# A change to a kernel

A Trainium2 kernel in raw Bass. Each change is traced through the code before it is run; then its result is given, and at the end why.

## The inputs

From the reference program:

~~~python
kernel_name = 'mk_adaln_d1_jaxref_r2_370ba4'
~~~

The reference program's inputs, by name, type and shape:

~~~text
L0_attn_x: float32 [8, 2048, 512]
L0_attn_time_decay: float32 [512]
L0_attn_time_first: float32 [512]
L0_attn_Wk: float32 [512, 512]
L0_attn_Wv: float32 [512, 512]
L0_attn_Wr: float32 [512, 512]
L0_attn_Wo: float32 [512, 512]
L0_attn_ln_gamma: float32 [512]
L0_attn_ln_beta: float32 [512]
L0_ffn_router_w0: float32 [512, 32]
L0_ffn_wg0: float32 [32, 512, 256]
L0_ffn_wu0: float32 [32, 512, 256]
L0_ffn_wd0: float32 [32, 256, 512]
L0_ffn_router_w1: float32 [512, 32]
L0_ffn_wg1: float32 [32, 512, 256]
L0_ffn_wu1: float32 [32, 512, 256]
L0_ffn_wd1: float32 [32, 256, 512]
L0_c: float32 [8, 512]
L0_wmod: float32 [512, 3072]
~~~

## The kernel

This version passes the check below. Parts that the changes do not touch are left out, as marked.

~~~python
from contextlib import ExitStack
import concourse.bass as bass
import concourse.mybir as mybir
P = 128
F32 = mybir.dt.float32
F32R = mybir.dt.float32r
BF16 = mybir.dt.bfloat16
U32 = mybir.dt.uint32
ALU = mybir.AluOpType
ACT = mybir.ActivationFunctionType
AX_X = mybir.AxisListType.X
EPS = 1e-5
TT = 512
TJ = TT // P
BANK = 512
NBANK = 8
CA1, SA, CB1, SB, GA, GBH = range(6)
# ... lines 18 to 20 left out
def wait(eng, sem, value):
    if isinstance(value, int) and value <= 0:
        return
    eng.wait_ge(sem, value)
def gate(eng, *waits):
    waits = [(sem, value if isinstance(value, int) else eng.to_reg(value)) for sem, value in waits]
    if not isinstance(waits[0][1], int):
        eng.wait_ge(waits[0][0], 1)
    for sem, value in waits:
        wait(eng, sem, value)
def cnt(b, s, per, k):
    if isinstance(b, int):
        return (4 * b + s) * per + k
    return b * (4 * per) + (s * per + k)
def dcnt(b, s, k=1):
    q = 16 * k
    if isinstance(b, int):
        return (2 * b + s // 2 + 1) * q
    return b * (2 * q) + (s // 2 + 1) * q
def jobs_of(s):
    first = (0, 4, 7, 10, 14)
    return range(first[s], first[s + 1])
JOBS = 14
SPLITS = 12
def jn(b, j, per, k):
    if isinstance(b, int):
# ... lines 47 to 53 stand in the diff
PARTS = ((0, 2048), (1024, 3072), (4096, 5120))
def build(nc, x, vec, wkvr, wo, rw, wex, cT, wmod, out):
    B, T, C = x.shape
    N = B * T
    KC = C // P
    STEPS = N // TT
    SPB = T // TT
    G, E = 2, rw.shape[1] // 2
    GE = G * E
    H = 256
    WROW = KC * 2 * H + (H // P) * C
    ROWS = GE * N // P
    TILES = 2 * N // P + E
    SLOTS = G * TILES
    COLS = -(-SLOTS // P)
    assert SPB == 4 and KC == 4 and C == BANK and TILES % 8 == 0 and N % P == 0 and E == B * 4
    assert GROUPS * SPB % NBANK == 0 and SPLITS == 3 * 4 and WROW == 3 * 1024
    xf = x.rearrange("b t c -> (b t) c")
    mod_d = nc.dram_tensor("mod_d", (B, 6 * C), F32, kind="Internal").ap()
    h2g_d = nc.dram_tensor("h2g_d", (N + P, 2 * C), F32, kind="Internal").ap()
    list_d = nc.dram_tensor("list_d", ((ROWS + 1) * P, 2), F32, kind="Internal").ap()
    wsp_d = nc.dram_tensor("wsp_d", (GE * P, 2 * WROW), F32, kind="Internal").ap()
    with ExitStack() as whole:
        ident = whole.enter_context(nc.sbuf_tensor("ident", [P, P], F32))
# ... lines 78 to 83 left out
def stage_a(nc, L):
    B, KC, GE, E, G, C = L["B"], L["KC"], L["GE"], L["E"], L["G"], L["C"]
    N, wex, out = L["N"], L["wex"], L["out"]
# ... lines 87 to 89 left out
    R = TJ * G
    with ExitStack() as ctx:
        def sb(name, shape, dt=F32):
            return ctx.enter_context(nc.sbuf_tensor(name, shape, dt))
        def sem(name):
            return nc.alloc_semaphore(name)
        xin = sb("xin", [P, 4, TJ, C])
        hb = sb("hb", [P, TJ, C])
        h2T = sb("h2T", [P, KC, TT])
        xTh = sb("xTh", [P, KC, TT], F32R)
        xTl = sb("xTl", [P, KC, TT], F32R)
        wTh = sb("wTh", [P, 3, KC, C], F32R)
        wTl = sb("wTl", [P, 3, KC, C], F32R)
        woh = sb("woh", [P, KC, C], F32R)
        wol = sb("wol", [P, KC, C], F32R)
        pw = sb("pw", [P, KC, TT])
        gs = sb("gs", [P, KC, 4])
        cs = sb("cs", [P, TT + 1])
        total = sb("total", [P, KC])
        kb = sb("kb", [P, TT])
        sg = sb("sg", [P, 2, TT])
        kv = sb("kv", [P, TT])
        wk = sb("wk", [P, TT])
        aa = sb("aa", [P, 2, TT])
# ... lines 114 to 126 stand in the diff
        nm = sb("nm", [P, R])
        d2 = sb("d2", [P, R])
        e2 = sb("e2", [P, R])
        den = sb("den", [P, R])
        hit = sb("hit", [P, 2, R, E])
        hits = sb("hits", [P, TJ, GE], BF16)
        qq = sb("qq", [P, TJ, GE])
        slf = sb("slf", [P, 2, R])
        mod = sb("mod", [P, 5, C])
        iota = sb("iota", [P, E])
        ones = sb("ones", [P, 1])
        tri = sb("tri", [P, P], BF16)
        oneb = sb("oneb", [P, P], BF16)
        bias = sb("bias", [P, 3, KC])
        tdc = sb("tdc", [P, KC])
        tfc = sb("tfc", [P, KC])
        gmc = sb("gmc", [P, KC])
        btc = sb("btc", [P, KC])
        half = sb("half", [P, TJ])
        stf, mvf, vaf, rsf = sb("stf", [P, TJ, 6]), sb("mvf", [P, TJ, 2]), sb("vaf", [P, TJ]), sb("rsf", [P, TJ])
        nmg = sb("nmg", [P, TJ])
        stg, mvg, vag, rsg = sb("stg", [P, TJ, 6]), sb("mvg", [P, TJ, 2]), sb("vag", [P, TJ]), sb("rsg", [P, TJ])
        stb, mvb, vab, rsb = sb("stb", [P, TJ, 6]), sb("mvb", [P, TJ, 2]), sb("vab", [P, TJ]), sb("rsb", [P, TJ])
        setup(nc, L, locals())
        x_in = [sem(f"x_in{i}") for i in range(4)]
        x1_out, h2_out, gb_out = sem("x1_out"), sem("h2_out"), sem("gb_out")
        modf_in, modb_in, ga_in = sem("modf_in"), sem("modb_in"), sem("ga_in")
        listed, zeroed = sem("listed"), sem("zeroed")
        stg_in, stg_out = sem("stg_in"), sem("stg_out")
        scattered = [sem("scattered0"), sem("scattered1")]
        proj_done = sem("proj_done")
        backT_done = sem("backT_done")
        logit_done = sem("logit_done")
        frontT_done = sem("frontT_done")
        out_done = sem("out_done")
        rank_done = sem("rank_done")
        k_biased = sem("k_biased")
        r_sig = sem("r_sig")
        s_hi = sem("s_hi")
        h2T_copied = sem("h2T_copied")
        lg_copied = sem("lg_copied")
        x_hi = sem("x_hi")
        stg_hi = sem("stg_hi")
        exped = sem("exped")
        z_ready = sem("z_ready")
        s_ready, s_split = sem("s_ready"), sem("s_split")
        f_rstd, g_rstd, b_rstd = sem("f_rstd"), sem("g_rstd"), sem("b_rstd")
        f_stats, f_aggr, f_var = sem("f_stats"), sem("f_aggr"), sem("f_var")
        h_half, h_ready = sem("h_half"), sem("h_ready")
        g_stats, g_aggr, g_var = sem("g_stats"), sem("g_aggr"), sem("g_var")
        g_nm = sem("g_nm")
        totaled = sem("totaled")
        x_split = sem("x_split")
        kv_ready, carry, wk_ready, scan = sem("kv_ready"), sem("carry"), sem("wk_ready"), sem("scan")
        wkv_ready = sem("wkv_ready")
        x1_ready = sem("x1_ready")
        b_stats, b_aggr, b_var = sem("b_stats"), sem("b_aggr"), sem("b_var")
        h2_half, h2_ready = sem("h2_half"), sem("h2_ready")
        top_max, top_idx = sem("top_max"), sem("top_idx")
        top_kept, idx_f, hit_ready, hits_ready = sem("top_kept"), sem("idx_f"), sem("hit_ready"), sem("hits_ready")
        rank_read, base_moved, at_hit, at_sum = sem("rank_read"), sem("base_moved"), sem("at_hit"), sem("at_sum")
        slot_ready, id_ready, w_ready = sem("slot_ready"), sem("id_ready"), sem("w_ready")
        wo_scaled, stg_lo = sem("wo_scaled"), sem("stg_lo")
# ... lines 190 to 196 left out
        def bank_free(pe, b, s, q):
            at = s * GROUPS + q - NBANK
            while isinstance(b, int) and at > -GROUPS and not worked(4 * b + at // GROUPS, at % GROUPS):
# ... lines 200 to 217 left out
        def _(sp):
            def load_x(b, s):
                row = (b * (4 * TT) + s * TT) if s < 4 else ((b + 1) % B) * (4 * TT) + (s - 4) * TT
                gate(sp, (x1_out, cnt(b, s - 4, 16, 16)), (h2_half, cnt(b, s - 4, 4, 4)))
                sp.dma_start(xin[:, s % 4], xf[bass.ds(row, TT), :].rearrange("(j p) c -> p j c", p=P)
                             ).then_inc(x_in[s % 4], 16)
            def store_x1(b, s):
                wait(sp, x1_ready, cnt(b, s, 4, 4))
                row = b * (4 * TT) + s * TT
                sp.dma_start(out[bass.ds(row, TT), :].rearrange("(j p) c -> p j c", p=P), xin[:, s % 4]
                             ).then_inc(x1_out, 16)
            def store_h2(b, s):
                wait(sp, h2_ready, cnt(b, s, 4, 4))
                row = b * (4 * TT) + s * TT
                sp.dma_start(h2g_d[bass.ds(row, TT), 0:C].rearrange("(j p) c -> p j c", p=P), h2[:]
                             ).then_inc(h2_out, 16)
            def spread_gate(b):
                sp.dma_start(h2g_d[bass.ds(b * (4 * TT), 4 * TT), C:2 * C],
                             mod_d[bass.ds(b, 1), GBH * C:(GBH + 1) * C].to_broadcast([4 * TT, C])
                             ).then_inc(gb_out, 16)
            def load_mod(b, first, n, sem_):
                sp.dma_start(mod[:, first:first + n, :].rearrange("p r c -> p (r c)"),
                             mod_d[bass.ds(b, 1), first * C:(first + n) * C].to_broadcast([P, n * C])
                             ).then_inc(sem_, 16)
            def split_at(b, j):
                e, part = (j - 2) // 3, (j - 2) % 3
                return bass.ds(b * (4 * P) + e * P, P), part
            def stage_out(b, j):
# ... lines 246 to 281 stand in the diff
            load_mod(0, CA1, 2, modf_in)
# ... lines 283 to 288 stand in the diff
            sp.dma_start(list_d[ROWS * P:(ROWS + 1) * P, :].rearrange("n c -> (n c)").unsqueeze(0),
                         pattern[0:1, 0:2 * P]).then_inc(listed, 16)
            zero = hit[:].rearrange("p k r e -> p (k r e)")
            for half in range(2):
                sp.dma_start(h2g_d[N:N + P, half * C:(half + 1) * C], zero).then_inc(zeroed, 16)
            sp.dma_start(out[N:N + P, :], zero).then_inc(zeroed, 16)
            for s in range(4):
                step(0, s, True)
            with sp.Fori(1, B) as b:
                for s in range(4):
                    step(b, s, False)
            store_x1(B, -1)
            store_h2(B, -1)
            stage_out(B - 1, JOBS - 1)
            sp.wait_ge(x1_out, 16 * 4 * B)
            sp.wait_ge(h2_out, 16 * 4 * B)
            sp.wait_ge(gb_out, 16 * B)
            sp.wait_ge(stg_out, 32 * SPLITS * B)
            for par in range(2):
# ... lines 308 to 313 stand in the diff
                nc.tensor.matmul(o, lh, rh, start=first, stop=False)
                nc.tensor.matmul(o, lh, rl, start=False, stop=False)
                return nc.tensor.matmul(o, ll, rh, start=False, stop=last)
            def project(b, s, dc, parts=(0, 1, 2)):
                d = slice(dc * P, (dc + 1) * P)
                for w in parts:
                    q = PROJ[dc][w]
                    bank_free(pe, b, s, q)
                    for k in range(KC):
                        if dc == 0 and w == 0:
                            pe.wait_ge(x_split, cnt(b, s, 4, k + 1))
                        last = split3(bank(s, q), wTh[:, w, k, d], wTl[:, w, k, d],
                                      xTh[:, k, :], xTl[:, k, :], k == 0, k == KC - 1)
                    last.then_inc(proj_done, 1)
            def back(b, s):
                pe.wait_ge(h2_ready, cnt(b, s - 1, 4, 4))
                for k in range(KC):
                    bank_free(pe, b, s, BACKT + k)
                    for j in range(TJ):
                        last = nc.tensor.transpose(bank(s, BACKT + k)[:, j * P:(j + 1) * P],
                                                   h2[:, j, k * P:(k + 1) * P], ident[:])
                    last.then_inc(backT_done, 1)
            def logits(b, s):
# ... lines 337 to 352 left out
            def output(b, s):
                pe.wait_ge(s_split, cnt(b, s - 1, 4, 4))
                if s == 1:
                    pe.wait_ge(stg_lo, jn(b, 1, 1, 1))
# ... lines 357 to 392 left out
                step(0, s, True)
            with pe.Fori(1, B) as b:
                for s in range(4):
                    step(b, s, False)
            output(B, 0)
            ranks(B, 0)
            back(B, 0)
            logits(B, 0)
            ranks(B, 1)
        @block.scalar
        def _(act):
            def chunk_k(b, s, dc):
                act.wait_ge(proj_done, cnt(b, s, 12, 3 * dc + 1))
                wait(act, kv_ready, cnt(b, s, 4, dc))
                nc.scalar.activation(kb[:], bank(s, PROJ[dc][0]), ACT.Identity,
                                     bias=bias[:, 0, dc:dc + 1]).then_inc(k_biased, 1)
            def chunk_r(b, s, dc):
                act.wait_ge(proj_done, cnt(b, s, 12, 3 * dc + 3))
                wait(act, s_split, cnt(b, s, 4, dc - 1))
                nc.scalar.activation(sg[:, dc % 2, :], bank(s, PROJ[dc][2]), ACT.Sigmoid,
                                     bias=bias[:, 2, dc:dc + 1]).then_inc(r_sig, 1)
            def hi(b, s, dc):
                act.wait_ge(s_ready, cnt(b, s, 4, dc + 1))
                wait(act, out_done, cnt(b, s - 1, 4, 4))
                nc.scalar.copy(sTh[:, dc, :], sg[:, dc % 2, :]).then_inc(s_hi, 1)
            def stage_hi(b, j):
                act.wait_ge(stg_in, jn(b, j, 16, 16))
                if j < 2:
                    act.wait_ge(wo_scaled, 2 * b + (j + 1))
# ... lines 422 to 435 stand in the diff
                    act.wait_ge(backT_done, cnt(b, s - 1, 4, k + 1))
                    wait(act, logit_done, cnt(b, s - 2, 1, 1))
                    if k == 0 and isinstance(b, int) and b == 0 and s == 1:
                        act.wait_ge(listed, 32)
                    nc.scalar.copy(h2T[:, k, :], bank(s, BACKT + k)).then_inc(h2T_copied, 1)
# ... lines 441 to 446 stand in the diff
                for j in range(TJ):
                    nc.scalar.activation(hb[:, j, :], hb[:, j, :], ACT.Identity,
                                         bias=nmg[:, j:j + 1], scale=rsg[:, j:j + 1]).then_inc(z_ready, 1)
            def front(b, s):
                for k in range(KC):
                    act.wait_ge(frontT_done, cnt(b, s + 1, 4, k + 1))
                    wait(act, proj_done, cnt(b, s, 12, 12))
                    nc.scalar.copy(xTh[:, k, :], bank(s, FRONTT + k)).then_inc(x_hi, 1)
            def step(b, s, first):
                back_too = not (first and s == 0)
# ... lines 457 to 466 stand in the diff
                chunk_k(b, s, 2)
                if back_too:
                    turned(b, s)
                hi(b, s, 1)
                stage_hi(b, jobs[1])
                chunk_r(b, s, 2)
                chunk_k(b, s, 3)
                if back_too:
                    logits(b, s)
                hi(b, s, 2)
                stage_hi(b, jobs[2])
                front(b, s)
                chunk_r(b, s, 3)
                hi(b, s, 3)
                for j in jobs[3:]:
                    stage_hi(b, j)
            normed(0, -1)
            front(0, -1)
            for s in range(4):
                step(0, s, True)
            with act.Fori(1, B) as b:
                for s in range(4):
                    step(b, s, False)
            soften(B, -2)
            turned(B, 0)
            logits(B, 0)
            soften(B, -1)
        @block.gpsimd
        def _(pool):
            def rstd(var_sem, var, per_done, rs, done, b, s):
                pool.wait_ge(var_sem, cnt(b, s, 1, 1))
                wait(pool, per_done, cnt(b, s - 1, 4, 4))
                nc.gpsimd.tensor_tensor(rs[:], var[:], half[:], ALU.pow).then_inc(done, 1)
            def receive(b, s, dc):
                pool.wait_ge(wkv_ready, cnt(b, s, 4, dc + 1))
                pool.wait_ge(r_sig, cnt(b, s, 4, dc + 1))
                nc.gpsimd.tensor_tensor(sg[:, dc % 2, :], sg[:, dc % 2, :], aa[:, dc % 2, :], ALU.mult
                                        ).then_inc(s_ready, 1)
            def scale_wo(b, j):
# ... lines 506 to 512 stand in the diff
                pool.wait_ge(stg_hi, jn(b, j, 1, 1))
# ... lines 514 to 521 stand in the diff
                nc.gpsimd.tensor_tensor(sTl[:, dc, :], sg[:, dc % 2, :], sTh[:, dc, :].bitcast(F32),
                                        ALU.subtract).then_inc(s_split, 1)
            def scatter(b, s, first, last):
                if first == 0:
                    if isinstance(b, int) and b == 0 and s == 0:
                        pool.wait_ge(listed, 32)
                    gate(pool, (slot_ready, cnt(b, s, 1, 1)), (w_ready, cnt(b, s, 2, 2)), (id_ready, cnt(b, s, 1, 1)))
                for i in range(first, last):
                    nc.gpsimd.indirect_dma_start(
                        out=list_d, out_offset=bass.IndirectOffsetOnAxis(ap=sidx[:, s % 2, i:i + 1], axis=0),
                        in_=pairs[:, s % 2, i, :], in_offset=None).then_inc(scattered[s % 2], 16)
            def step(b, s, first):
                old = not (first and s < 2)
                jobs = list(jobs_of(s))
                rstd(f_var, vaf, h_ready, rsf, f_rstd, b, s + 1)
# ... lines 537 to 555 stand in the diff
                receive(b, s, 2)
                if old:
                    scatter(b, s - 2, 10, 12)
                lo(b, s, 2)
                stage_lo(b, jobs[2])
                if old:
                    scatter(b, s - 2, 12, 16)
                receive(b, s, 3)
                lo(b, s, 3)
                for j in jobs[3:]:
                    stage_lo(b, j)
            rstd(f_var, vaf, h_ready, rsf, f_rstd, 0, 0)
            rstd(g_var, vag, z_ready, rsg, g_rstd, 0, 0)
            for s in range(4):
                step(0, s, True)
            with pool.Fori(1, B) as b:
                for s in range(4):
                    step(b, s, False)
            rstd(b_var, vab, h2_ready, rsb, b_rstd, B, -1)
            scatter(B, -2, 0, 16)
            scatter(B, -1, 0, 16)
            pool.wait_ge(scattered[0], 2 * B * 16 * 16)
            pool.wait_ge(scattered[1], 2 * B * 16 * 16)
        @block.vector
        def _(dve):
            V = nc.vector
            def norm_front(b, s, part):
                u = s % 4
                if part == 0:
                    dve.wait_ge(x_in[u], 16 * (b + s // 4 + 1) if isinstance(b, int) else b * 16 + (s // 4 + 1) * 16)
# ... lines 586 to 588 left out
                    for j in range(TJ):
                        gate(dve, (f_stats, cnt(b, s, 4, j + 1)),
# ... lines 591 to 594 left out
                    V.tensor_scalar(vaf[:], mvf[:, :, 1], EPS, None, ALU.add).then_inc(f_var, 1)
                elif part == 1:
                    if s % 4 == 0:
                        row = b + s // 4
                        dve.wait_ge(modf_in, 16 * (row + 1) if isinstance(b, int) else b * 16 + (s // 4 + 1) * 16)
                    wait(dve, frontT_done, cnt(b, s - 1, 4, 4))
                    for j in range(TJ):
                        V.scalar_tensor_tensor(out=hb[:, j, :], in0=xin[:, u, j, :], scalar=mvf[:, j, 0:1],
                                               in1=mod[:, CA1, :], op0=ALU.subtract, op1=ALU.mult).then_inc(h_half, 1)
                elif part == 2:
                    dve.wait_ge(f_rstd, cnt(b, s, 1, 1))
                    for j in range(TJ):
                        dve.wait_ge(h_half, cnt(b, s, 4, j + 1))
                        V.scalar_tensor_tensor(out=hb[:, j, :], in0=hb[:, j, :], scalar=rsf[:, j:j + 1],
                                               in1=mod[:, SA, :], op0=ALU.mult, op1=ALU.add).then_inc(h_ready, 1)
                    for j in range(TJ):
                        dve.wait_ge(h_ready, cnt(b, s, 4, j + 1))
                        wait(dve, g_aggr, cnt(b, s - 1, 4, 4))
                        V.bn_stats(stg[:, j, :], hb[:, j, :]).then_inc(g_stats, 1)
                    for j in range(TJ):
                        gate(dve, (g_stats, cnt(b, s, 4, j + 1)),
# ... lines 616 to 619 left out
                    V.tensor_scalar(vag[:], mvg[:, :, 1], EPS, None, ALU.add).then_inc(g_var, 1)
# ... lines 621 to 625 left out
            def split_x(b, s):
                for k in range(KC):
                    dve.wait_ge(x_hi, cnt(b, s + 1, 4, k + 1))
                    V.tensor_tensor(xTl[:, k, :], bank(s, FRONTT + k), xTh[:, k, :].bitcast(F32),
                                    ALU.subtract).then_inc(x_split, 1)
            def chunk(b, s, dc):
# ... lines 632 to 635 left out
                V.scalar_tensor_tensor(out=kv[:], in0=bank(s, PROJ[dc][1]), scalar=bias[:, 1, dc:dc + 1],
                                       in1=kb[:], op0=ALU.add, op1=ALU.mult).then_inc(kv_ready, 1)
# ... lines 638 to 649 left out
                V.tensor_tensor_scan(cs[:, 1:TT + 1], ones[:, 0:1].to_broadcast([P, TT]), wk[:],
                                     cs[:, 0:1], ALU.mult, ALU.add).then_inc(scan, 1)
# ... lines 652 to 654 left out
                V.scalar_tensor_tensor(out=aa[:, u, :], in0=kv[:], scalar=tfc[:, dc:dc + 1],
                                       in1=cs[:, 0:TT], op0=ALU.mult, op1=ALU.add).then_inc(wkv_ready, 1)
            def residual(b, s):
                u = s % 4
                for j in range(TJ):
                    dve.wait_ge(out_done, cnt(b, s, 4, j + 1))
                    V.tensor_tensor(xin[:, u, j, :], bank(s + 1, OUTP + j), xin[:, u, j, :],
                                    ALU.add).then_inc(x1_ready, 1)
# ... lines 663 to 665 left out
                for j in range(TJ):
                    gate(dve, (b_stats, cnt(b, s, 4, j + 1)),
# ... lines 668 to 671 left out
                V.tensor_scalar(vab[:], mvb[:, :, 1], EPS, None, ALU.add).then_inc(b_var, 1)
            def modulate(b, s):
                if s == 0:
                    dve.wait_ge(modb_in, (b + 1) * 16 if isinstance(b, int) else b * 16 + 16)
                wait(dve, h2_out, cnt(b, s - 1, 16, 16))
                wait(dve, backT_done, cnt(b, s - 1, 4, 4))
                for j in range(TJ):
                    V.scalar_tensor_tensor(out=h2[:, j, :], in0=xin[:, s % 4, j, :], scalar=mvb[:, j, 0:1],
                                           in1=mod[:, CB1, :], op0=ALU.subtract, op1=ALU.mult).then_inc(h2_half, 1)
                dve.wait_ge(b_rstd, cnt(b, s, 1, 1))
                for j in range(TJ):
                    dve.wait_ge(h2_half, cnt(b, s, 4, j + 1))
                    V.scalar_tensor_tensor(out=h2[:, j, :], in0=h2[:, j, :], scalar=rsb[:, j:j + 1],
                                           in1=mod[:, SB, :], op0=ALU.mult, op1=ALU.add).then_inc(h2_ready, 1)
            def topk(b, s):
                for r in range(R):
                    if r == 0:
                        gate(dve, (lg_copied, cnt(b, s, 1, 1)),
                             (top_idx, cnt(b, s - 1, 8, 8)), (top_kept, cnt(b, s - 1, 2, 2)))
                    V.max(m8[:, r, :], lgt[:, r, :]).then_inc(top_max, 1)
                for r in range(R):
                    gate(dve, (top_max, cnt(b, s, 8, r + 1)), (idx_f, cnt(b, s - 1, 1, 1)))
                    V.max_index(i8[:, r, :], m8[:, r, :], lgt[:, r, :]).then_inc(top_idx, 1)
                wait(dve, exped, cnt(b, s - 1, 9, 9))
                V.tensor_scalar(nm[:], m8[:, :, 0], -1.0, None, ALU.mult).then_inc(top_kept, 1)
                V.tensor_tensor(d2[:], m8[:, :, 1], m8[:, :, 0], ALU.subtract).then_inc(top_kept, 1)
                dve.wait_ge(top_idx, cnt(b, s, 8, 8))
                wait(dve, hit_ready, cnt(b, s - 1, 1, 1))
                V.tensor_copy(ixf[:], i8[:, :, 0:2]).then_inc(idx_f, 1)
                dve.wait_ge(idx_f, cnt(b, s, 1, 1))
                wait(dve, at_sum, cnt(b, s - 1, 1, 1))
                if isinstance(b, int) and b == 0 and s == 0:
                    dve.wait_ge(zeroed, 48)
                V.tensor_tensor(hit[:], iota[:].unsqueeze(1).unsqueeze(1).to_broadcast([P, 2, R, E]),
                                ixf[:].rearrange("p r k -> p k r").unsqueeze(3).to_broadcast([P, 2, R, E]),
                                ALU.is_equal).then_inc(hit_ready, 1)
                dve.wait_ge(hit_ready, cnt(b, s, 1, 1))
                wait(dve, rank_done, cnt(b, s - 1, 1, 1))
                V.tensor_tensor(hits[:].rearrange("p j e -> p (j e)"), hit[:, 0].rearrange("p r e -> p (r e)"),
                                hit[:, 1].rearrange("p r e -> p (r e)"), ALU.add).then_inc(hits_ready, 1)
            def place(b, s):
                u = s % 2
                o = bank(s + 2, RANK)
                dve.wait_ge(rank_done, cnt(b, s, 1, 1))
                wait(dve, base_moved, cnt(b, s - 1, 1, 1))
                wait(dve, at_hit, cnt(b, s - 1, 1, 1))
                V.tensor_tensor(qq[:], o[:, 0:TJ * GE].rearrange("p (j e) -> p j e", j=TJ),
                                base[:].unsqueeze(1).to_broadcast([P, TJ, GE]), ALU.add).then_inc(rank_read, 1)
                dve.wait_ge(rank_read, cnt(b, s, 1, 1))
                V.tensor_tensor(base[:], o[:, TJ * GE:(TJ + 1) * GE], base[:], ALU.add).then_inc(base_moved, 1)
                dve.wait_ge(base_moved, cnt(b, s, 1, 1))
# ... lines 723 to 735 stand in the diff
                dve.wait_ge(at_sum, cnt(b, s, 1, 1))
                V.tensor_copy(sidx[:, u, :].rearrange("p (r k) -> p k r", k=2), slf[:]).then_inc(slot_ready, 1)
            def step(b, s, first):
                norm_front(b, s + 1, 1)
                if not (first and s < 2):
                    topk(b, s - 2)
                chunk(b, s, 0)
                norm_front(b, s + 1, 2)
                if not (first and s == 0):
                    residual(b, s - 1)
                norm_front(b, s + 1, 3)
                if not (first and s < 2):
                    place(b, s - 2)
                if not (first and s == 0):
                    modulate(b, s - 1)
                chunk(b, s, 1)
                chunk(b, s, 2)
                norm_front(b, s + 2, 0)
                chunk(b, s, 3)
                split_x(b, s)
            for part in range(4):
                norm_front(0, 0, part)
            split_x(0, -1)
            norm_front(0, 1, 0)
# ... lines 760 to 770 left out
def setup(nc, L, A):
    B, KC, C, E, GE = L["B"], L["KC"], L["C"], L["E"], L["GE"]
    ps, ident = L["ps"], L["ident"]
    names = ("xin", "hb", "wTh", "wTl", "pw", "gs", "kb", "kv", "wk", "h2", "rws", "iota", "ones", "tri",
             "oneb", "bias", "tdc", "tfc", "gmc", "btc", "half", "hit", "h2T", "pairs", "mod", "aa", "sg")
    (xin, hb, wTh, wTl, pw, gs, kb, kv, wk, h2, rws, iota, ones, tri,
     oneb, bias, tdc, tfc, gmc, btc, half, hit, h2T, pairs, mod, aa, sg) = (A[n] for n in names)
# ... lines 778 to 784 left out
    ORDER = (SA, CA1, GA, SB, CB1, GBH)
    with ExitStack() as ctx:
        def sem(name):
            return nc.alloc_semaphore(name)
# ... lines 789 to 816 left out
        def _(pool):
# ... lines 818 to 822 left out
            g.memset(half[:], -0.5)
            g.memset(hit[:], 0.0)
# ... lines 825 to 834 left out
            g.iota(iota[:], [[1, E]], base=0, channel_multiplier=0, allow_small_or_imprecise_dtypes=True)
# ... lines 836 to 841 left out
        def _(act):
# ... lines 843 to 846 left out
            for w in range(3):
                act.wait_ge(scaled, KC * (w + 1))
                nc.scalar.copy(wTh[:, w], raw[w]).then_inc(hi, 1)
# ... lines 850 to 869 left out
        def _(dve):
# ... lines 871 to 884 left out
            V.tensor_copy(bias[:].rearrange("p w k -> p (w k)"), ps[:, 6, 0:3 * KC])
            for w in range(3):
                dve.wait_ge(hi, w + 1)
                V.tensor_tensor(wTl[:, w], raw[w], wTh[:, w].bitcast(F32), ALU.subtract)
# ... lines 889 to 901 left out
            for i, r in enumerate(ORDER):
# ... lines 903 to 906 left out
                elif r in (CA1, CB1):
                    V.tensor_scalar(mrow[i], p, 1.0, None, ALU.add).then_inc(row_done, 1)
                else:
# ... lines 910 to 914 left out
                    V.scalar_tensor_tensor(out=mrow[i], in0=sign, scalar=-1.0, in1=size, op0=ALU.add,
                                           op1=ALU.mult).then_inc(row_done, 1)
                    dve.wait_ge(row_done, i + 1)
def stage_c(nc, L):
    KC, C, H, N, E, GE, G, B = L["KC"], L["C"], L["H"], L["N"], L["E"], L["GE"], L["G"], L["B"]
    ROWS, TILES, SLOTS, COLS = L["ROWS"], L["TILES"], L["SLOTS"], L["COLS"]
    ps, ident, base, first_entry = L["ps"], L["ident"], L["base"], L["first_entry"]
    h2g_d, list_d, wsp_d, wex, out = L["h2g_d"], L["list_d"], L["wsp_d"], L["wex"][1], L["out"]
# ... lines 923 to 928 left out
    with ExitStack() as ctx:
        def sb(name, shape, dt=F32):
            return ctx.enter_context(nc.sbuf_tensor(f"c_{name}", shape, dt))
        def sem(name):
            return ctx.enter_context(nc.semaphore(f"c_{name}"))
# ... lines 934 to 974 left out
        x_hi, x_lo, silu, h_ready, h_hi, h_lo = (sem(n) for n in ("x_hi", "x_lo", "silu", "h_ready", "h_hi", "h_lo"))
        wc_ready, y_ready, added = sem("wc_ready"), sem("y_ready"), sem("added")
        stg_in, stg_hi, stg_lo, stg_out = sem("stg_in"), sem("stg_hi"), sem("stg_lo"), sem("stg_out")
        def cp(it, s, k=1):
# ... lines 979 to 981 left out
        def job(it, k, per=1):
# ... lines 983 to 985 left out
        def _(sp):
            def expert(n):
                return sp.value_load(eord[0:1, bass.ds(n, 1)], min_val=0, max_val=GE - 1)
            def weights(it, s):
# ... lines 990 to 993 left out
                if isinstance(n, int) and n < W:
# ... lines 995 to 997 left out
                for sem_, used, a, z in loads:
                    gate(sp, (used, cp(it, s - W)))
# ... lines 1000 to 1004 left out
            def split_in(it, k):
                rows = bass.ds(it * P, P)
                wait(sp, stg_out, job(it, k - 1, 32))
                sp.dma_start(stg[:], wex[rows, k * 1024:(k + 1) * 1024]).then_inc(stg_in, 16)
            def split_out(it, k):
                rows = bass.ds(it * P + E * P, P)
                sp.wait_ge(stg_lo, job(it, k))
                for col, tile in zip(PARTS[k], (sgh[:].bitcast(F32), stg[:])):
                    sp.dma_start(wsp_d[rows, col:col + 1024], tile).then_inc(stg_out, 16)
# ... lines 1014 to 1022 left out
            with sp.Fori(1, E) as it:
                turn(it, True)
            sp.wait_ge(stg_out, E * 3 * 32)
            with sp.Fori(E, NIT) as it:
# ... lines 1027 to 1031 left out
        def _(pool):
# ... lines 1033 to 1046 left out
            for n in range(SLOTS):
# ... lines 1048 to 1050 left out
                nc.gpsimd.indirect_dma_start(
                    out=out, out_offset=bass.IndirectOffsetOnAxis(ap=idx[:, n:n + 1], axis=0),
                    in_=yo[:, n % 4, :], in_offset=None, compute_op=ALU.add).then_inc(added, 16)
# ... lines 1054 to 1057 left out
        def _(pe):
# ... lines 1059 to 1070 left out
            def gate_up(it, s):
# ... lines 1072 to 1074 left out
                wait(pe, h_ready, cp(it, s - 2))
# ... lines 1076 to 1079 left out
            def turn_h(it, s):
                v = s % 2
                pe.wait_ge(h_ready, cp(it, s))
# ... lines 1083 to 1120 left out
        def _(act):
            def swish(it, s):
                act.wait_ge(gu_done, cp(it, s))
                wait(act, h_ready, cp(it, s - 2))
                nc.scalar.activation(sil[:, s % 2, :], ps[:, s % 2, 0:H], ACT.Silu).then_inc(silu, 1)
            def xhi(it, s):
                act.wait_ge(xT_done, cp(it, s))
                wait(act, gu_done, cp(it, s - 2))
                nc.scalar.copy(xh[:, s % 2].rearrange("p k t -> p (k t)"), ps[:, 4 + s % 2, :]).then_inc(x_hi, 1)
            def hhi(it, s):
                act.wait_ge(hT_done, cp(it, s))
                wait(act, y_done, cp(it, s - 2))
                nc.scalar.copy(hTh[:, s % 2].rearrange("p q t -> p (q t)"), ps[:, 2 + s % 2, 0:H]).then_inc(h_hi, 1)
            def weight(it, s):
                wait(act, y_ready, cp(it, s - 4))
                nc.scalar.copy(wc[:, s % 4:s % 4 + 1], ws[:, bass.ds(it * 8 + s, 1)]).then_inc(wc_ready, 1)
            def stage_hi(it, k):
                act.wait_ge(stg_in, job(it, k, 16))
                nc.scalar.copy(sgh[:], stg[:]).then_inc(stg_hi, 1)
# ... lines 1140 to 1152 left out
            with act.Fori(1, E) as it:
                turn(it, splitting=True)
            with act.Fori(E, NIT - 1) as it:
# ... lines 1156 to 1158 left out
        def _(dve):
# ... lines 1160 to 1165 left out
            def find_lists():
                V.memset(ones[:], 1.0)
                link(V.tensor_tensor(tiles[:], base[:], first_entry[:], ALU.subtract))
                link(V.tensor_scalar(tiles[:], tiles[:], P - 1.0, None, ALU.add))
# ... lines 1170 to 1175 left out
                for g in range(G):
                    last = V.tensor_tensor_scan(cum[:, g * E:(g + 1) * E], ones[:, 0:1].to_broadcast([P, E]),
                                                tiles[:, g * E:(g + 1) * E], start[:, g:g + 1], ALU.mult, ALU.add)
# ... lines 1179 to 1181 left out
                V.tensor_scalar(lim[:], sgrp[:], 1.0 * E, E - 1.0, ALU.mult, ALU.add)
                link(V.tensor_tensor(loc[:], slot[:], sg288[:], ALU.subtract))
# ... lines 1184 to 1186 left out
                link(V.tensor_tensor(deep[:], deep[:], sg288[:], ALU.add))
                link(V.scalar_tensor_tensor(out=place[:], in0=lane[:], scalar=1.0 * PER, in1=deep[:],
                                            op0=ALU.mult, op1=ALU.add))
                cumb = cum[:].unsqueeze(1).to_broadcast([P, COLS, GE])
                link(V.tensor_tensor(past[:], cumb, place[:].unsqueeze(2).to_broadcast([P, COLS, GE]), ALU.is_le))
                V.tensor_reduce(eidx[:], past[:], AX_X, ALU.add)
                link(V.tensor_tensor(ended[:], past[:], cumb, ALU.mult))
                link(V.tensor_reduce(began[:], ended[:], AX_X, ALU.max))
                V.tensor_tensor(over[:], eidx[:], lim[:], ALU.is_gt)
                link(V.tensor_tensor(began[:], began[:], sg288[:], ALU.max))
                link(V.tensor_tensor(began[:], place[:], began[:], ALU.subtract))
                link(V.scalar_tensor_tensor(out=row[:], in0=eidx[:], scalar=1.0 * (N // P), in1=began[:],
                                            op0=ALU.mult, op1=ALU.add))
                link(V.scalar_tensor_tensor(out=row[:], in0=over[:], scalar=2.0 * ROWS, in1=row[:],
                                            op0=ALU.mult, op1=ALU.add))
# ... lines 1202 to 1213 left out
            def hidden(it, s):
# ... lines 1215 to 1217 left out
                V.tensor_tensor(hh[:, v, :], ps[:, v, H:2 * H], sil[:, v, :], ALU.mult).then_inc(h_ready, 1)
            def xlo(it, s):
                dve.wait_ge(x_hi, cp(it, s))
                V.tensor_tensor(xl[:, s % 2].rearrange("p k t -> p (k t)"), ps[:, 4 + s % 2, :],
                                xh[:, s % 2].rearrange("p k t -> p (k t)").bitcast(F32), ALU.subtract).then_inc(x_lo, 1)
            def hlo(it, s):
                dve.wait_ge(h_hi, cp(it, s))
                V.tensor_tensor(hTl[:, s % 2].rearrange("p q t -> p (q t)"), ps[:, 2 + s % 2, 0:H],
                                hTh[:, s % 2].rearrange("p q t -> p (q t)").bitcast(F32), ALU.subtract).then_inc(h_lo, 1)
# ... lines 1227 to 1232 left out
            def stage_lo(it, k):
                dve.wait_ge(stg_hi, job(it, k))
                V.tensor_tensor(stg[:].bitcast(F32R), stg[:], sgh[:].bitcast(F32), ALU.subtract).then_inc(stg_lo, 1)
            def turn(it, first=False, splitting=False, final=False):
                for s in range(8):
# ... lines 1238 to 1243 left out
                    if splitting and s in (0, 3, 6):
                        stage_lo(it, s // 3)
# ... lines 1246 to 1250 left out
            with dve.Fori(1, E) as it:
                turn(it, splitting=True)
            with dve.Fori(E, NIT - 1) as it:
# ... lines 1254 to 1256 left out
def kernel(**inputs):
# ... lines 1258 to 1262 left out
    E, C, H = a["L0_ffn_wg0"].shape
    KC, HC = C // P, H // P
    def experts(i):
        wg, wu = (a[f"L0_ffn_{n}{i}"].reshape(E, KC, P, H) for n in ("wg", "wu"))
        gu = np.stack([wg, wu], axis=3).transpose(0, 2, 1, 3, 4).reshape(E * P, KC * 2 * H)
        wd = a[f"L0_ffn_wd{i}"].reshape(E, HC, P, C).transpose(0, 2, 1, 3).reshape(E * P, HC * C)
# ... lines 1269 to 1290 left out
~~~

## The check

Each version is built for the chip and then run in the instruction-level simulator with its race detector on. The run must end, and the outputs must be finite and agree with the reference within bounds. A version can fail by a data race, a semaphore race, a deadlock, NaN or inf, wrong values, a read of memory that it has not written, or a refusal by the build. The simulator fills memory that was never written with NaN and refuses most reads of bytes that still belong to an earlier tile.

## Change 1, to the kernel above

~~~diff
--- before.py
+++ after.py
@@ -47,7 +47,7 @@
         return (b * JOBS + j) * per + k
     return b * (JOBS * per) + (j * per + k)
 def jout(b, j):
-    done = max(j - 2, 0)
+    done = j if j < 0 else max(j - 2, 0)
     if isinstance(b, int):
         return (b * SPLITS + done) * 32
     return b * (SPLITS * 32) + done * 32
@@ -114,13 +114,12 @@
         sTh = sb("sTh", [P, KC, TT], F32R)
         sTl = sb("sTl", [P, KC, TT], F32R)
         h2 = sb("h2", [P, TJ, C])
-        sraw = sb("sraw", [P, 1024])
+        sraw = sb("sraw", [P, 2, 1024])
         shigh = sb("shigh", [P, 1024], F32R)
         sidx = sb("sidx", [P, 2, R * 2], U32)
         pairs = sb("pairs", [P, 2, R * 2, 2])
         rws = sb("rws", [P, KC, GE])
         lgt = sb("lgt", [P, R, E])
-        ex = sb("ex", [P, R, E])
         m8 = sb("m8", [P, R, 8])
         i8 = sb("i8", [P, R, 8], U32)
         ixf = sb("ixf", [P, R, 2])
@@ -246,36 +245,46 @@
                 wait(sp, stg_lo, jn(b, j, 1, 1))
                 if j >= 2:
                     rows, part = split_at(b, j)
-                    for col, tile in zip(PARTS[part], (shigh[:].bitcast(F32), sraw[:])):
+                    for col, tile in zip(PARTS[part], (shigh[:].bitcast(F32), sraw[:, j % 2])):
                         sp.dma_start(wsp_d[rows, col:col + 1024], tile).then_inc(stg_out, 16)
-            def stage_in(b, j, first):
-                if not (first and j == 0):
-                    stage_out(b - 1 if j == 0 else b, (j - 1) % JOBS)
-                    wait(sp, stg_out, jout(b, j))
+            def stage_in(b, j):
+                if j >= JOBS:
+                    b, j = b + 1, j - JOBS
+                gate(sp, (stg_lo, jn(b, j - 2, 1, 1)), (stg_out, jout(b, j - 1)))
+                u = j % 2
                 if j < 2:
                     src = L["wo"][j * 2 * P:(j + 1) * 2 * P, :].rearrange("(k p) d -> p k d", p=P)
-                    sp.dma_start(sraw[:].rearrange("p (k d) -> p k d", k=2), src).then_inc(stg_in, 16)
+                    sp.dma_start(sraw[:, u].rearrange("p (k d) -> p k d", k=2), src).then_inc(stg_in, 16)
                 else:
                     rows, part = split_at(b, j)
-                    sp.dma_start(sraw[:], wex[0][rows, part * 1024:(part + 1) * 1024]).then_inc(stg_in, 16)
+                    sp.dma_start(sraw[:, u], wex[0][rows, part * 1024:(part + 1) * 1024]).then_inc(stg_in, 16)
             def step(b, s, first):
                 jobs = list(jobs_of(s))
-                if s == 0 and not first:
-                    load_mod(b, GA, 1, ga_in)
-                stage_in(b, jobs[0], first)
+                def stored(j):
+                    if not (first and j == 0):
+                        stage_out(b - 1 if j == 0 else b, (j - 1) % JOBS)
+                def loaded(j):
+                    if not (first and j == 0):
+                        stage_in(b, j + 1)
+                stored(jobs[0])
                 load_x(b, s + 2)
+                loaded(jobs[0])
                 if s == 2:
-                    wait(sp, h_ready, cnt(b, 3, 4, 4))
+                    gate(sp, (wo_scaled, 2 * b + 2), (h_ready, cnt(b, 3, 4, 4)))
                     load_mod((b + 1) % B, CA1, 2, modf_in)
-                stage_in(b, jobs[1], first)
+                    load_mod((b + 1) % B, GA, 1, ga_in)
+                stored(jobs[1])
                 if not (first and s == 0):
                     store_x1(b, s - 1)
+                loaded(jobs[1])
+                if not (first and s == 0):
                     store_h2(b, s - 1)
                 if s == 0 and not first:
                     wait(sp, h2_ready, cnt(b, -1, 4, 4))
                     load_mod(b, CB1, 2, modb_in)
                 for j in jobs[2:]:
-                    stage_in(b, j, first)
+                    stored(j)
+                    loaded(j)
                 if s == 3:
                     spread_gate(b)
             load_x(0, 0)
@@ -283,6 +292,8 @@
             load_x(0, 1)
             load_mod(0, CB1, 2, modb_in)
             load_mod(0, GA, 1, ga_in)
+            stage_in(0, 0)
+            stage_in(0, 1)
             rows = list_d[0:ROWS * P, :].rearrange("(p a n) c -> p a (n c)", p=P, n=8 * P)
             pattern = h2T[:].rearrange("p k t -> p (k t)")
             sp.dma_start(rows, pattern.unsqueeze(1).to_broadcast([P, ROWS // (8 * P), 8 * P * 2])).then_inc(listed, 16)
@@ -308,6 +319,8 @@
                 sp.wait_ge(x_in[par], 16 * (B + 1))
                 sp.wait_ge(x_in[2 + par], 16 * B)
             sp.wait_ge(modf_in, 16 * (B + 1))
+            sp.wait_ge(ga_in, 16 * (B + 1))
+            sp.wait_ge(stg_in, 16 * (JOBS * B + 1))
         @block.tensor
         def _(pe):
             def split3(o, lh, ll, rh, rl, first, last):
@@ -422,14 +435,16 @@
                     wait(act, out_done, cnt(b, -1, 4, 4))
                     dst = woh[:, 2 * j:2 * j + 2, :].rearrange("p k d -> p (k d)")
                 else:
+                    wait(act, stg_out, jout(b, j))
                     dst = shigh[:]
-                nc.scalar.copy(dst, sraw[:]).then_inc(stg_hi, 1)
+                nc.scalar.copy(dst, sraw[:, j % 2]).then_inc(stg_hi, 1)
             def soften(b, s):
                 act.wait_ge(top_kept, cnt(b, s, 2, 2))
+                act.wait_ge(top_idx, cnt(b, s, 8, 8))
                 wait(act, w_ready, cnt(b, s - 1, 2, 2))
                 nc.scalar.activation(e2[:], d2[:], ACT.Exp).then_inc(exped, 1)
                 for r in range(R):
-                    nc.scalar.activation(ex[:, r, :], lgt[:, r, :], ACT.Exp, bias=nm[:, r:r + 1],
+                    nc.scalar.activation(lgt[:, r, :], lgt[:, r, :], ACT.Exp, bias=nm[:, r:r + 1],
                                          accum_out=den[:, r:r + 1]).then_inc(exped, 1)
             def turned(b, s):
                 for k in range(KC):
@@ -441,6 +456,7 @@
             def logits(b, s):
                 act.wait_ge(logit_done, cnt(b, s - 1, 1, 1))
                 wait(act, top_idx, cnt(b, s - 2, 8, 8))
+                wait(act, exped, cnt(b, s - 2, 9, 9))
                 nc.scalar.copy(lgt[:].rearrange("p r e -> p (r e)"), bank(s, LOGIT)[:, 0:R * E]).then_inc(lg_copied, 1)
             def normed(b, s):
                 act.wait_ge(g_nm, cnt(b, s + 1, 1, 1))
@@ -457,10 +473,10 @@
                 jobs = list(jobs_of(s))
                 chunk_k(b, s, 0)
                 chunk_r(b, s, 0)
+                if not (first and s < 2):
+                    soften(b, s - 2)
                 hi(b, s, 0)
                 normed(b, s)
-                if not (first and s < 2):
-                    soften(b, s - 2)
                 chunk_k(b, s, 1)
                 stage_hi(b, jobs[0])
                 chunk_r(b, s, 1)
@@ -506,7 +522,7 @@
                 if j == 0:
                     pool.wait_ge(ga_in, (b + 1) * 16 if isinstance(b, int) else b * 16 + 16)
                 pool.wait_ge(stg_in, jn(b, j, 16, 16))
-                half = sraw[:].rearrange("p (k d) -> p k d", k=2)
+                half = sraw[:, j].rearrange("p (k d) -> p k d", k=2)
                 nc.gpsimd.tensor_tensor(half, half, mod[:, GA:GA + 1, :].to_broadcast([P, 2, C]),
                                         ALU.mult).then_inc(wo_scaled, 1)
             def stage_lo(b, j):
@@ -514,8 +530,8 @@
                 if j < 2:
                     dst, high = (t[:, 2 * j:2 * j + 2, :].rearrange("p k d -> p (k d)") for t in (wol, woh))
                 else:
-                    dst, high = sraw[:].bitcast(F32R), shigh[:]
-                nc.gpsimd.tensor_tensor(dst, sraw[:], high.bitcast(F32), ALU.subtract).then_inc(stg_lo, 1)
+                    dst, high = sraw[:, j % 2].bitcast(F32R), shigh[:]
+                nc.gpsimd.tensor_tensor(dst, sraw[:, j % 2], high.bitcast(F32), ALU.subtract).then_inc(stg_lo, 1)
             def lo(b, s, dc):
                 pool.wait_ge(s_hi, cnt(b, s, 4, dc + 1))
                 wait(pool, out_done, cnt(b, s - 1, 4, 4))
@@ -537,19 +553,19 @@
                 if s == 0:
                     scale_wo(b, 0)
                 receive(b, s, 0)
+                if s == 0:
+                    scale_wo(b, 1)
                 lo(b, s, 0)
                 rstd(g_var, vag, z_ready, rsg, g_rstd, b, s + 1)
                 if not (first and s == 0):
                     rstd(b_var, vab, h2_ready, rsb, b_rstd, b, s - 1)
+                stage_lo(b, jobs[0])
                 if old:
                     scatter(b, s - 2, 0, 5)
-                stage_lo(b, jobs[0])
                 receive(b, s, 1)
                 if old:
                     scatter(b, s - 2, 5, 7)
                 lo(b, s, 1)
-                if s == 0:
-                    scale_wo(b, 1)
                 if old:
                     scatter(b, s - 2, 7, 10)
                 stage_lo(b, jobs[1])
@@ -723,13 +739,13 @@
                 V.tensor_tensor(hit[:].rearrange("p k r e -> p k (r e)"), hit[:].rearrange("p k r e -> p k (r e)"),
                                 qq[:].rearrange("p j e -> p (j e)").unsqueeze(1).to_broadcast([P, 2, R * E]),
                                 ALU.mult).then_inc(at_hit, 1)
+                dve.wait_ge(at_hit, cnt(b, s, 1, 1))
+                wait(dve, slot_ready, cnt(b, s - 1, 1, 1))
+                V.tensor_reduce(slf[:], hit[:], AX_X, ALU.add).then_inc(at_sum, 1)
                 dve.wait_ge(exped, cnt(b, s, 9, 9))
                 wait(dve, scattered[u], dcnt(b, s - 2, 16))
                 wv = pairs[:, u, :, 1].rearrange("p (r k) -> p r k", k=2)
                 V.reciprocal(wv[:, :, 0], den[:]).then_inc(w_ready, 1)
-                dve.wait_ge(at_hit, cnt(b, s, 1, 1))
-                wait(dve, slot_ready, cnt(b, s - 1, 1, 1))
-                V.tensor_reduce(slf[:], hit[:], AX_X, ALU.add).then_inc(at_sum, 1)
                 dve.wait_ge(w_ready, cnt(b, s, 2, 1))
                 V.tensor_tensor(wv[:, :, 1], e2[:], wv[:, :, 0], ALU.mult).then_inc(w_ready, 1)
                 V.tensor_scalar(pairs[:, u, :, 0], pairs[:, u, :, 0], 2.0 * TT, None, ALU.add).then_inc(id_ready, 1)
~~~

### Trace

1. The hunks in order.
   - `jout`: negative `j` now gives a negative `done`.
   - Buffers: `sraw` becomes two slots of 1024 fp32, and `ex` is dropped.
   - SP: `stage_out` reads slot `j % 2`. `stage_in` is gated on `stg_lo` and `stg_out`. `step` is split into `stored` and `loaded`, loading one job ahead. The GA load moves to s == 2.
   - SP prologue: `stage_in(0, 0)` and `stage_in(0, 1)`. Tail: waits on `ga_in` and `stg_in`.
   - ACT: `stage_hi` waits on `stg_out`. `soften` writes exponentials over `lgt` and waits `top_idx`. `logits` waits `exped`. `soften` is issued earlier.
   - Pool: slotted `sraw`; `scale_wo(b, 1)` and `stage_lo(b, jobs[0])` move earlier.
   - DVE: the `slf` reduce moves before the `exped` wait.

2. Sizes. `zero`, which is 2·R·E wide, is stored into C = 512 columns, and R = TJ·G = 8, so E = 32 and B = 8. `sraw` grows by 4096 bytes per partition and `ex` frees 8·32·4 = 1024, so growth is 3 KiB. The left-out allocations prevent a total. Nothing printed points to an overflow.

3. `jout` and the slot gates. Job (b, 0) uses slot 0, last held by job (b−1, 12). `jn(b, -2, 1, 1)` = 14b − 1, which is the `stg_lo` count after job 12. `jout(b, -1)` = (12b − 1)·32, which covers the stores through job 12, the 11th split of that batch. Job 1: `jout(b, 0)` = 12b·32, so job 13 is stored. Job 4: `jout(b, 3)` = (12b + 1)·32, so job 2 is stored. At 14, `stage_in` wraps to (b+1, 0), and 14 is even, so parity carries over. The slot is free before every reload.

4. `stg_out` increments. `stored(j)` issues job j−1's two stores, and `loaded(j)` then waits for every split through j−1, that is, for everything issued so far. No later store is in flight at that wait. ACT's `wait(act, stg_out, jout(b, j))` asks for the splits before j; store j cannot be issued until `stg_lo` of j, which follows that ACT copy. That count is unambiguous.

5. `stg_in` increments. Is there still only one load in flight per counted value? Formerly `stage_in(j)` followed `stage_out(j-1)`, whose `stg_lo` wait implied that load j−1 had been consumed. Now the prologue issues `stage_in(0, 0)` then `stage_in(0, 1)`. For job 0 the gate values are `jn(0, -2, 1, 1)` = −1 and `jout(0, -1)` = −32; for job 1 they are 0 and 0. `wait` returns at once for value <= 0, so neither load waits on anything. Both end in `.then_inc(stg_in, 16)` on the same semaphore.

6. The consumers. Pool's `scale_wo(0, 0)` does `pool.wait_ge(stg_in, jn(b, j, 16, 16))` = 16, then reads and writes `sraw[:, 0]`. ACT's `stage_hi(0, 0)` waits for 16 too. Can 16 be reached without load 0 having landed? The Trainium skill's DMA page says a DMA's 16 is one +1 per participating engine, that the engines finish independently, and that a wait for the first DMA's count can pass on early completions of the second when two in-flight DMAs share a semaphore. It also says that one issuing queue does not order completion. So 10 increments from load 0 and 6 from load 1 meet the wait while part of slot 0 is still being written.

7. Is there another wait between the two loads? SP issues them consecutively after `load_mod(0, GA, 1, ga_in)`, with no `wait_ge` on `stg_in` between. Pool's `ga_in` wait concerns a third DMA on another semaphore. Nothing printed orders load 1's increments after the wait for 16.

8. Steady state. Load j+1 is issued at `loaded(j)`, after `stg_lo` of j−1. Load j was issued at `loaded(j-1)`. `stg_lo` of j−1 says that load j−1 was consumed, not that load j landed. For j = 2, loads 2 and 3 may therefore be outstanding while ACT waits for (14b + 3)·16. The same ambiguity recurs in each batch. By contrast `x_in` holds one semaphore per slot, which is the arrangement that the skill's warning calls for.

9. GA load. It moves to step s == 2 behind `wo_scaled` ≥ 2b + 2, so both reads of `mod[:, GA]` for batch b are complete. `ga_in` then reaches 16(b + 2), and `scale_wo(b+1, 0)` waits for 16(b + 2). The prior load was consumed before this one is issued, and the tail value 16(B + 1) matches. This place is sound.

10. `lgt` in place of `ex`. `soften` waits `top_idx` 8 of s, so `max` and `max_index` have finished reading `lgt`. `logits` rewrites it only after `exped` 9 of s−2, which covers the last activation. Each activation reads and writes the same row elementwise, one row per r, so no row is needed after its overwrite.

11. Order of moved work. `soften(b, s-2)` now follows `chunk_r(b, s, 0)`. DVE issues `topk(b, s-2)` before `chunk(b, s, 0)`, and its `exped` wait for s−3 was met a step earlier, so ACT does not wait in a circle. `scale_wo(b, 1)` needs load (b, 1), which SP issues at `loaded(0)` after `stg_lo` of job 13 of b−1, and Pool issues that at the end of its previous step. `stage_lo(jobs[0])` needs `stage_hi`, which needs `g_nm` and `chunk_k` 1 before it; neither depends on the displaced scatter. No cycle appears.

12. `place`. The reduce into `slf` keeps its `at_hit` and `slot_ready` waits, and the reciprocal keeps `exped` and `scattered`. Only the order changes, and `sidx` still waits `at_sum`.

13. Weighing. Slots, stores, `lgt` and the queue orders hold up. The defect is the shared `stg_in`: from the first two prologue loads, the waits for 16 can be met by increments of either load. It is present in the program structure on every schedule. The resulting stale or overlapping read of `sraw[:, 0]` is a consequence of that ambiguous count, so the forecast is a semaphore race reported ahead of any value error.

Verdict before the run: it fails with a semaphore race (chance of passing: 5 in 100).

### Result

The version failed with a semaphore race.

~~~text
SemaphoreRace: Pool (I-4280) waits for semaphore $133 stg_in >= 16, which can be met by SP (I-330) (incremented it to 16) and also by SP (I-331) (incremented it to 32): on hardware the wait may pass after either.
~~~

## Trying a fix

Steps 5 to 8 found this. I-330 and I-331 are `stage_in(0, 0)` and `stage_in(0, 1)`; Pool I-4280 is the `>= 16` wait of `scale_wo(0, 0)`. The repair needs one `stg_in` per slot, counting seven loads a batch, so prefetching survives.

~~~diff
--- before.py
+++ after.py
@@ -47,4 +47,9 @@
         return (b * JOBS + j) * per + k
     return b * (JOBS * per) + (j * per + k)
+def jin(b, j):
+    half = JOBS // 2
+    if isinstance(b, int):
+        return (b * half + j // 2 + 1) * 16
+    return b * (half * 16) + (j // 2 + 1) * 16
 def jout(b, j):
     done = j if j < 0 else max(j - 2, 0)
@@ -152,5 +157,5 @@
         modf_in, modb_in, ga_in = sem("modf_in"), sem("modb_in"), sem("ga_in")
         listed, zeroed = sem("listed"), sem("zeroed")
-        stg_in, stg_out = sem("stg_in"), sem("stg_out")
+        stg_in, stg_out = [sem("stg_in0"), sem("stg_in1")], sem("stg_out")
         scattered = [sem("scattered0"), sem("scattered1")]
         proj_done = sem("proj_done")
@@ -255,8 +260,8 @@
                 if j < 2:
                     src = L["wo"][j * 2 * P:(j + 1) * 2 * P, :].rearrange("(k p) d -> p k d", p=P)
-                    sp.dma_start(sraw[:, u].rearrange("p (k d) -> p k d", k=2), src).then_inc(stg_in, 16)
+                    sp.dma_start(sraw[:, u].rearrange("p (k d) -> p k d", k=2), src).then_inc(stg_in[u], 16)
                 else:
                     rows, part = split_at(b, j)
-                    sp.dma_start(sraw[:, u], wex[0][rows, part * 1024:(part + 1) * 1024]).then_inc(stg_in, 16)
+                    sp.dma_start(sraw[:, u], wex[0][rows, part * 1024:(part + 1) * 1024]).then_inc(stg_in[u], 16)
             def step(b, s, first):
                 jobs = list(jobs_of(s))
@@ -321,5 +326,5 @@
             sp.wait_ge(modf_in, 16 * (B + 1))
             sp.wait_ge(ga_in, 16 * (B + 1))
-            sp.wait_ge(stg_in, 16 * (JOBS * B + 1))
+            sp.wait_ge(stg_in[0], 16 * (JOBS // 2 * B + 1))
         @block.tensor
         def _(pe):
@@ -430,5 +435,5 @@
                 nc.scalar.copy(sTh[:, dc, :], sg[:, dc % 2, :]).then_inc(s_hi, 1)
             def stage_hi(b, j):
-                act.wait_ge(stg_in, jn(b, j, 16, 16))
+                act.wait_ge(stg_in[j % 2], jin(b, j))
                 if j < 2:
                     act.wait_ge(wo_scaled, 2 * b + (j + 1))
@@ -522,5 +527,5 @@
                 if j == 0:
                     pool.wait_ge(ga_in, (b + 1) * 16 if isinstance(b, int) else b * 16 + 16)
-                pool.wait_ge(stg_in, jn(b, j, 16, 16))
+                pool.wait_ge(stg_in[j % 2], jin(b, j))
                 half = sraw[:, j].rearrange("p (k d) -> p k d", k=2)
                 nc.gpsimd.tensor_tensor(half, half, mod[:, GA:GA + 1, :].to_broadcast([P, 2, C]),
~~~

Load j+2 is the next on job j's semaphore, and its gate on `stg_lo` of j puts it after both the Pool and ACT waits for load j. Job (b, j) waits for (7b + j // 2 + 1)·16; slot 0 ends at 16(7B + 1), matching the extra wrapped load. One more semaphore is allocated. The remaining risk is a fault hidden behind the first, in the space total or in left-out lines; the printed orders of stores, `lgt` and GA appear sound. Chance of passing: 85 in 100.

The patched version passed the check.

The pass confirms that the two waits on each slot's `stg_in` are no longer ambiguous and that no further fault shows in the check; the patched version was not run on a chip. The patch cures the fault and keeps the load one job ahead, at the price of one more semaphore. SP's tail waits only on `stg_in[0]`; slot 1's last load, job 13, is already waited for by `stage_hi`. No other place to mend shows.

## Why change 1 failed

The deciding rule is in the message and in the Trainium skill's page on DMA: engines finish independently, so a later DMA's early increments can fill an earlier count. A DMA's increment that a wait for another DMA's count did not count is safe only when it is ordered after that wait or after the increments that the wait counted. Before the change, `stage_out` for job j-1 waited on `stg_lo` before load j was issued, which kept one load in flight. A chip is harmed: slot 0 may be scaled while partly unwritten.

The trace in hindsight. Steps 5 to 7 decided it, and step 8 carries it to loads 2 and 3 of each batch. The counts in steps 3, 8 and 9 recount correctly: 14b - 1, (12b - 1)·32, (14b + 3)·16 and 16(b + 2).

Step 4 is false in "`stored(j)` issues job j−1's two stores": when job j-1 is 0 or 1, `stage_out` issues none, because of `if j >= 2`. Its conclusion survives.

Step 2 formed no SBUF total, since allocations are left out; the patched version, with the same buffers, settles that they fit. The patched version also keeps the lines that steps 9 to 12 judge, and its pass agrees with them.

To carry over. When a change prefetches one DMA further ahead, check whether two DMAs that raise the same semaphore can now be in flight before the wait for the first one's count has passed; slotting the buffer does not slot the semaphore.
